# A change to a kernel

A Trainium2 kernel in raw Bass. Each change is traced through the code before it is run; then its result is given, and at the end why.

## The inputs

From the reference program:

~~~python
kernel_name = 'mk_gnn_ffn_d1_gnn_r8_44c12b'
~~~

The reference program's inputs, by name, type and shape:

~~~text
x: float32 [6250, 256]
src: int32 [106250]
dst: int32 [106250]
edge_type_400: int32 [106250]
L0_gnn_rel1: float32 [400, 256]
L0_gnn_W_in1: float32 [256, 256]
L0_gnn_W_out1: float32 [256, 256]
L0_gnn_W_loop1: float32 [256, 256]
L0_gnn_b1: float32 [256]
L0_gnn_rel2: float32 [400, 256]
L0_gnn_W_in2: float32 [256, 256]
L0_gnn_W_out2: float32 [256, 256]
L0_gnn_W_loop2: float32 [256, 256]
L0_gnn_b2: float32 [256]
L0_gnn_res: float32 [1]
L0_gnn_mu_w: float32 [256, 256]
L0_gnn_mu_b: float32 [256]
L0_ffn_Wr: float32 [256, 8]
L0_ffn_br: float32 [8]
L0_ffn_W1: float32 [8, 256, 512]
L0_ffn_b1: float32 [8, 512]
L0_ffn_W2: float32 [8, 512, 256]
L0_ffn_b2: float32 [8, 256]
L0_ffn_gamma: float32 [256]
L0_ffn_beta: float32 [256]
~~~

## The kernel

This version passes the check below. Parts that the changes do not touch are left out, as marked.

~~~python
from contextlib import ExitStack
import concourse.bass as bass
from concourse import mybir
ALU = mybir.AluOpType
ACT = mybir.ActivationFunctionType
F32 = mybir.dt.float32
I32 = mybir.dt.int32
U32 = mybir.dt.uint32
F32R = mybir.dt.float32r
AX_X = mybir.AxisListType.X
ds = bass.ds
P = 128
NODES, DIM = 6250, 256
DC = DIM // P
CHUNK = 2 * P
CHUNKS = -(-NODES // CHUNK)
# ... lines 17 to 20 left out
GROUP = 4
RING = 16
GROUPS_IN_RING = RING // GROUP
TILES_HALF = -(-HALF // (P * RING)) * RING
TILES = 2 * TILES_HALF
GROUPS = TILES // GROUP
STEPS = TILES // RING
WIN = 80
PAIRS = GROUPS // 2
# ... lines 30 to 37 left out
TYPE_ROWS = GROUPS // 2
# ... lines 39 to 49 left out
BUFS = 4
CAPACITY = float(-(-NODES * 5 // (4 * EXPERTS)))
def wait_past(eng, sem, value):
    if not isinstance(value, int) or value > 0:
        eng.wait_ge(sem, value)
def wait_apart(eng, sem, value, passed):
    if not isinstance(value, int) or value > 0:
        eng.wait_ge(sem, value)
        eng.sem_inc(passed, 1)
def over_chunks(eng, *stages, ring=2, deep=None):
    unroll = deep or ring
    def turn(c, step, q):
        for lag, stage in stages:
            if not isinstance(c, int) or 0 <= c - lag < CHUNKS:
# ... lines 64 to 67 left out
    last = max(lag for lag, _ in stages)
    apart = 2 if deep else 1 - -last // ring
# ... lines 70 to 74 left out
    for c in range(CHUNKS // unroll * unroll, CHUNKS + last):
        turn(c, c // unroll, c % unroll)
class Scope:
# ... lines 78 to 82 left out
        self.nc.clear_and_free_semaphores(self.sems)
        self.nc.all_engine_barrier()
    def sb(self, name, shape, dt=F32):
        return self.ctx.enter_context(self.nc.sbuf_tensor(f"{self.name}_{name}", shape, dt))
    def ps(self, name, shape, dt=F32):
        return self.ctx.enter_context(self.nc.psum_tensor(f"{self.name}_{name}", shape, dt))
    def sem(self, name):
        self.sems.append(self.nc.alloc_semaphore(f"{self.name}_{name}"))
        return self.sems[-1]
def parts(c):
    return LAST_PARTS if isinstance(c, int) and c == CHUNKS - 1 else 2
def width(c):
    return P * parts(c)
def rows_of(dram, c, n=2):
    return dram[ds(c * CHUNK, n * P), :].rearrange("(j p) d -> p j d", p=P)
def product(pe, out, a, b, first=True, last=True):
# ... lines 99 to 104 stand in the diff
    with ExitStack() as ctx:
        s = Scope(nc, ctx, "set")
        dst_i = s.sb("dst_i", [P, TILES], I32)
        types_i = s.sb("types_i", [P, 2 * GROUP * P], I32)
        real = s.sb("real", [P, TILES])
        reach = s.sb("reach", [P, 2, PAIRS])
        ends = s.sb("ends", [P, 2])
        spread = s.sb("spread", [P, 2, PAIRS])
        half_at = s.sb("half_at", [P, PAIRS])
        acc_at = s.sb("acc_at", [P, PAIRS])
        span = s.sb("span", [P, PAIRS])
        span_max = s.sb("span_max", [P, 1])
        x_rows = s.sb("x_rows", [P, BUFS, 2, DIM])
        e_rows = s.sb("e_rows", [P, BUFS, 2, DIM])
        stats = s.sb("stats", [P, BUFS, 2, 6])
        mv = s.sb("mv", [P, BUFS, 2, 2])
        rstd = s.sb("rstd", [P, BUFS, 2])
        tr = [s.ps(f"tr{b}", [P, DC, CHUNK]) for b in range(BUFS)]
# ... lines 123 to 146 left out
        passed = s.sem("passed")
        block = ctx.enter_context(nc.Block())
        @block.sync
        def _(sp):
# ... lines 151 to 162 left out
        def _(pool):
# ... lines 164 to 185 left out
        def _(dve):
            def lowest_and_highest(c, *place):
                if isinstance(c, int) and c == 1:
                    dve.wait_ge(tables, 1)
                    dve.scalar_tensor_tensor(real[:], K["dst"][:], float(FAR), K["dst"][:],
                                             ALU.is_lt, ALU.mult).then_inc(chain, 1)
                    dve.tensor_reduce(reach[:, 0], K["dst"][:].rearrange("p (g t) -> p g t", t=2 * GROUP), AX_X,
                                      ALU.min).then_inc(reached, 1)
                    dve.wait_ge(chain, 1)
                    dve.tensor_reduce(reach[:, 1], real[:].rearrange("p (g t) -> p g t", t=2 * GROUP), AX_X,
                                      ALU.max).then_inc(reached, 1)
            def of_all_rows(c, *place):
                if isinstance(c, int) and c == 5:
                    dve.wait_ge(reach_turned, 1)
                    for h, op in enumerate((ALU.min, ALU.max)):
                        dve.tensor_reduce(ends[0:PAIRS, h:h + 1], turned[0:PAIRS, h], AX_X, op).then_inc(ends_done, 1)
                    for h, sign in enumerate((-1.0, 1.0)):
                        dve.wait_ge(ends_done, h + 1)
                        dve.tensor_scalar(spread[0:PAIRS, h], K["ident"][0:PAIRS, 0:PAIRS], ends[0:PAIRS, h:h + 1], sign,
                                          ALU.mult, ALU.mult).then_inc(spread_done, 1)
            def edge_tables(c, *place):
                if not isinstance(c, int) or c != 3:
# ... lines 208 to 210 left out
                dve.tensor_tensor(K["dst_rel"][:].rearrange("p (g t) -> p g t", t=2 * GROUP),
                                  K["dst"][:].rearrange("p (g t) -> p g t", t=2 * GROUP),
                                  minus_gmin.unsqueeze(2).to_broadcast([P, PAIRS, 2 * GROUP]), ALU.add).then_inc(chain, 1)
                dve.tensor_tensor(acc_at[:], half_at[:], minus_gmin, ALU.subtract).then_inc(chain, 1)
# ... lines 215 to 226 left out
                dve.tensor_scalar(K["minus_type"][:], K["type_of"][:], -1.0, None, ALU.mult).then_inc(chain, 1)
                dve.tensor_copy(K["ident_r"][:], K["ident"][:]).then_inc(chain, 1)
            def moments(c, b, n):
# ... lines 230 to 233 left out
                for j in range(2):
                    wait_apart(dve, stats_done, 2 * c + 1 + j, passed)
                    dve.bn_aggr(mv[:, b, j], stats[:, b, j]).then_inc(mv_done, 1)
            def normalize(c, b, n):
# ... lines 238 to 240 left out
                for j in range(2):
                    ins = dve.tensor_scalar(e_rows[:, b, j], x_rows[:, b, j], mv[:, b, j, 0:1],
                                            rstd[:, b, j:j + 1], ALU.subtract, ALU.mult)
# ... lines 244 to 248 left out
        def _(pe):
            pe.wait_ge(consts, 9)
            def transpose(c, b, n):
                pe.wait_ge(emb_done, c + 1)
                wait_past(pe, copied, c + 1 - BUFS)
                for k in range(DC):
                    for j in range(2):
                        ins = pe.transpose(tr[b][:, k, j * P:(j + 1) * P],
                                           e_rows[:, b, j, k * P:(k + 1) * P], K["ident"][:])
                ins.then_inc(tr_done, 1)
            def turn_reach(c, *place):
                if isinstance(c, int) and c == 2:
# ... lines 261 to 264 left out
            def widen_ends(c, *place):
                if isinstance(c, int) and c == 2:
# ... lines 267 to 273 left out
        def _(act):
# ... lines 275 to 279 left out
            act.copy(K["dst"][:], dst_i[:]).then_inc(tables, 1)
            act.wait_ge(types_in, 16)
            act.copy(K["typ"][0:TYPE_ROWS], types_i[0:TYPE_ROWS]).then_inc(tables, 1)
            act.wait_ge(consts, 9)
            def copy(c, b, n):
                act.wait_ge(tr_done, c + 1)
                act.copy(columns(K, ds(c, 1)).rearrange("p o k n -> p (o k) n"), tr[b][:]).then_inc(copied, 1)
            def clear(c, b, n):
                act.copy(K["acc"][:, ds(c * CHUNK, CHUNK), :], K["zeros"][:]).then_inc(zeroed, 1)
                act.copy(K["deg"][:, ds(c * CHUNK, CHUNK)],
                         K["zeros"][:].rearrange("p n k -> p (n k)")[:, 0:CHUNK]).then_inc(zeroed, 1)
            over_chunks(act, (0, copy), (0, clear), ring=BUFS)
def over_groups(eng, *stages, rolled=False):
    def turn(i, q):
        for lag, stage in stages:
            step = i + (q - lag) // GROUPS_IN_RING
            g = GROUPS_IN_RING * i + q - lag
            if not isinstance(g, int) or 0 <= g < GROUPS:
                stage(g, (q - lag) % GROUPS_IN_RING, step)
    apart = 2 if rolled else STEPS
    for i in range(apart):
        for q in range(GROUPS_IN_RING):
            turn(i, q)
    if rolled:
        with eng.Fori(apart, STEPS) as i:
            for q in range(GROUPS_IN_RING):
                turn(i, q)
    for t in range(max(lag for lag, _ in stages)):
        turn(STEPS + t // GROUPS_IN_RING, t % GROUPS_IN_RING)
def phase_edges(nc, K, layer, nodes, rel, nodes_t, matrices):
    first = layer == 0
    with ExitStack() as ctx:
        s = Scope(nc, ctx, f"edge{layer}")
        rel_hi = s.sb("rel_hi", [P, RCHUNKS, DIM], F32R)
        rel_lo = s.sb("rel_lo", [P, FULL, DIM], F32R)
        pick = s.sb("pick", [P, P], F32R)
        hot = s.sb("hot", [P, 2, RCHUNKS, GROUP * P], F32R)
        w_raw = K["work"][:].rearrange("p a b f -> p (a b f)")
        xg = [w_raw.rearrange("p (t d) -> p t d", d=DIM), s.sb("xg", [P, RING // 2, DIM])[:]]
        rel_sb = xg[1][:, RING // 2 - RCHUNKS:, :]
        m_hi = s.sb("m_hi", [P, 2, GROUP, DIM + 2], F32R)
        m_lo = s.sb("m_lo", [P, 2, GROUP, DIM], F32R)
        sel = s.sb("sel", [P, GROUPS_IN_RING, GROUP * WIN + P - WIN], F32R)
        sums_sb = s.sb("sums_sb", [WIN, 2, DIM + 2])
        shifted = s.sb("shifted", [P, GROUP])
        win_base = s.sb("win_base", [P, 1])
        rg = [s.ps(f"rg{b}", [P, GROUP, DIM]) for b in range(2)]
        typ = [s.ps(f"typ{b}", [P, GROUP * P]) for b in range(2)]
# ... lines 328 to 333 stand in the diff
        rel_in = s.sem("rel_in")
# ... lines 335 to 340 stand in the diff
        hot_act = s.sem("hot_act")
        rel_done = s.sem("rel_done")
        rel_tile = s.sem("rel_tile")
        messages = s.sem("messages")
        hi_done = s.sem("hi_done")
        lo_done = s.sem("lo_done")
        filled = s.sem("filled")
        summed = s.sem("summed")
        sums_copied = s.sem("sums_copied")
        turned = s.sem("turned")
        added = s.sem("added")
        win_step = s.sem("win_step")
        win_selected = s.sem("win_selected")
        win_summed = s.sem("win_summed")
        win_added = s.sem("win_added")
        passed = s.sem("passed")
        matrices_in = s.sem("matrices_in")
        if first:
# ... lines 359 to 362 left out
        def _(sp):
# ... lines 364 to 368 left out
            if first:
                sp.wait_ge(rel_in, 48)
                for at in range(0, CHUNKS, 5):
                    chunks = slice(at, at + 5)
                    sp.dma_start(nodes_t[chunks].rearrange("c p f -> p c f"),
                                 columns(K, chunks).rearrange("p c k n -> p c (k n)")).then_inc(columns_out, 16)
            sp.wait_ge(messages, GROUPS - 2)
            for k, matrix in enumerate(matrices):
                sp.dma_start(w_raw[:, k * DC * DIM:(k + 1) * DC * DIM].rearrange("p (c m) -> p c m", c=DC),
                             matrix.rearrange("(c p) m -> p c m", p=P)).then_inc(matrices_in, 16)
            sp.wait_ge(matrices_in, 16 * len(matrices))
            if first:
                sp.wait_ge(columns_out, 16 * CHUNKS // 5)
        @block.gpsimd
        def _(pool):
            def gather(g, q, i):
                if isinstance(g, int) and g == GROUPS_IN_RING - 1:
                    pool.wait_ge(rel_split, 3)
                for t in range(GROUP):
                    if t < GROUP - 1:
                        wait_past(pool, rel_tile, (GROUP - 1) * (g - 2) + t + 1)
                    else:
# ... lines 391 to 403 stand in the diff
                    act.activation(hot[:, q % 2, c], typ[q % 2][:], ACT.Abs,
                                   bias=K["minus_type"][:, c:c + 1]).then_inc(distances, 1)
            def one_hot(g, q, i):
                for c in range(HOT_ACT):
                    act.wait_ge(distances, HOT_ACT * g + c + 1)
                    ins = act.activation(hot[:, q % 2, c], hot[:, q % 2, c].bitcast(F32), ACT.Relu,
                                         bias=1.0, scale=-1.0)
                ins.then_inc(hot_act, 1)
            def copy_sums(g, q, i):
                if q % 2 == 1:
                    act.wait_ge(summed, g // 2 + 1)
                    act.copy(sums_sb[:, q // 2], sums[q // 2][0:WIN, :]).then_inc(sums_copied, 1)
            def clear(c):
                if c == 0:
                    act.wait_ge(columns_out, 16 * CHUNKS // 5)
                act.copy(K["acc"][:, ds(ACC_W + c * CHUNK, CHUNK), :], K["zeros"][:]).then_inc(cleared, 1)
            def clear_one(g, q, i):
                if first and CLEAR_AT <= g < CLEAR_AT + CHUNKS:
                    clear(g - CLEAR_AT)
            def later(stage):
                def run(g, q, i):
                    if not isinstance(g, int) or g > 0:
# ... lines 426 to 430 left out
            with act.If(widest >= WIN):
                if first:
                    for c in range(CHUNKS):
                        clear(c)
                over_groups(act, (0, later(distance)), (2, high), (0, later(one_hot)), rolled=True)
            with act.Else():
                over_groups(act, (0, later(distance)), (2, high), (0, later(one_hot)), (3, copy_sums), (0, clear_one))
        @block.vector
        def _(dve):
            dve.memset(rel_sb[:, FULL, :], 0.0).then_inc(rel_zero, 1)
            dve.memset(sel[:].bitcast(F32), 0.0).then_inc(filled, 1)
            def one_hot(g, q, i):
                dve.wait_ge(distances, HOT_ACT * (g + 1))
                for c in range(HOT_ACT, RCHUNKS):
                    ins = dve.tensor_scalar(hot[:, q % 2, c], typ[q % 2][:], K["type_of"][:, c:c + 1], None,
                                            ALU.is_equal)
                ins.then_inc(hot_done, 1)
# ... lines 448 to 462 stand in the diff
            def add(b, base, acc_at):
                part = K["acc"][:, ds(acc_at, WIN), :]
                ins = dve.tensor_tensor(part, part, sums_t[b][:, 0:DC, :].rearrange("p k n -> p n k"), ALU.add)
                if first:
                    part = K["deg"][:, ds(base, WIN)]
                    ins = dve.tensor_tensor(part, part, sums_t[b][:, DC, :], ALU.add)
                return ins
            def short():
                def one_window(g, q, i):
                    select(sel_at(q, 0, GROUP * WIN).rearrange("p (t n) -> p t n", n=WIN),
                           K["dst_rel"][:, ds(GROUP * g, GROUP)])
                def add_window(g, q, i):
                    if q % 2 == 0:
                        return
                    p = g // 2
                    half_at = 0 if p < PAIRS // 2 else ACC_W
                    acc_at = dve.value_load(K["acc_at"][0:1, p:p + 1], min_val=half_at, max_val=half_at + ACC_W - WIN)
                    dve.wait_ge(turned, p + 1)
                    wait_past(dve, added, p)
# ... lines 482 to 488 stand in the diff
                    dve.wait_ge(cleared, CHUNKS)
                def pick_row(g, q, i):
                    if q % 2 == 0:
                        wait_past(dve, typ_done, g)
                        wait_past(dve, picked, 2 * i + q // 2)
                        dve.tensor_copy(pick[0:TYPE_ROWS], K["ident"][0:TYPE_ROWS, ds(2 * i + q // 2, 1)]
                                        .to_broadcast([TYPE_ROWS, P])).then_inc(picked, 1)
                def all_windows(g, q, i):
                    half_at = dve.value_load(K["half_at"][0:1, ds(2 * i + q // 2, 1)], min_val=0, max_val=ACC_W)
                    dve.memset(win_base[:], -float(WIN)).then_inc(win_step, 1)
                    with dve.Fori(0, WINDOWS) as w:
                        dve.wait_ge(win_step, g * (2 * WINDOWS + 1) + 2 * w + 1)
                        dve.tensor_scalar(win_base[:], win_base[:], float(WIN), None, ALU.add).then_inc(win_step, 1)
                        dve.wait_ge(win_step, g * (2 * WINDOWS + 1) + 2 * w + 2)
                        dve.tensor_scalar(shifted[:], K["dst"][:, ds(GROUP * g, GROUP)], win_base[:, 0:1], None,
                                          ALU.subtract).then_inc(win_step, 1)
                        dve.wait_ge(win_step, g * (2 * WINDOWS + 1) + 2 * w + 3)
                        select(sel_at(q, 0, GROUP * WIN).rearrange("p (t n) -> p t n", n=WIN),
# ... lines 507 to 513 stand in the diff
            dve.wait_ge(rel_in, 48)
            dve.tensor_copy(rel_hi[:], rel_sb).then_inc(rel_split, 1)
            dve.wait_ge(rel_split, 1)
            dve.tensor_tensor(rel_lo[:], rel_sb[:, 0:FULL, :], rel_hi[:, 0:FULL, :].bitcast(F32),
                              ALU.subtract).then_inc(rel_split, 1)
            dve.tensor_tensor(rel_hi[32:32 + REST, FULL, :], rel_sb[32:32 + REST, FULL, :],
                              rel_hi[32:32 + REST, FULL, :].bitcast(F32), ALU.subtract).then_inc(rel_split, 1)
            dve.memset(m_hi[:, :, :, DIM:].bitcast(F32), 0.0).then_inc(filled, 1)
            dve.wait_ge(filled, 2)
            dve.memset(m_hi[:, :, :, DIM:DIM + 1].bitcast(F32), 1.0).then_inc(filled, 1)
            widest = dve.value_load(K["span"][0:1, 0:1], min_val=0, max_val=2 * FAR)
            with dve.If(widest >= WIN):
                long()
            with dve.Else():
                short()
        @block.tensor
        def _(pe):
            def spread_types(g, q, i):
                if isinstance(g, int):
                    row = K["ident_r"][0:TYPE_ROWS, g // 2:g // 2 + 1].to_broadcast([TYPE_ROWS, P])
# ... lines 534 to 536 left out
                pe.matmul(typ[q % 2][:], row, K["typ"][0:TYPE_ROWS, q % 2 * GROUP * P:(q % 2 + 1) * GROUP * P],
                          start=True, stop=True).then_inc(typ_done, 1)
            def spread_later(g, q, i):
                if not isinstance(g, int) or g > 1:
                    spread_types(g, q, i)
            def relation_rows(g, q, i):
                if isinstance(g, int) and g == 0:
                    pe.wait_ge(rel_split, 3)
                    pe.wait_ge(filled, 3)
                pe.wait_ge(hot_done, g + 1)
                pe.wait_ge(hot_act, g + 1)
                for t in range(GROUP):
                    for c in range(RCHUNKS):
                        for part in (rel_hi, rel_lo) if c < FULL else (rel_hi,):
                            ins = pe.matmul(rg[q % 2][:, t, :], hot[:, q % 2, c, t * P:(t + 1) * P], part[:, c, :],
                                            start=(c == 0 and part is rel_hi), stop=(c == FULL))
                    if t < GROUP - 1:
                        ins.then_inc(rel_tile, 1)
# ... lines 555 to 562 stand in the diff
                                        stop=(q % 2 == 1 and t == GROUP - 1))
                    if q % 2 == 1:
                        ins.then_inc(summed, 1)
                def turn_over(g, q, i):
                    if q % 2 == 0:
                        return
                    pe.wait_ge(sums_copied, g // 2 + 1)
                    for k in range(DC):
                        ins = pe.transpose(sums_t[q // 2][:, k, :], sums_sb[:, q // 2, k * P:(k + 1) * P],
                                           K["ident"][0:WIN, 0:WIN])
                    if first:
                        ins = pe.transpose(sums_t[q // 2][:, DC, :],
                                           sums_sb[:, q // 2, DIM:DIM + 1].to_broadcast([WIN, P]),
                                           K["ident"][0:WIN, 0:WIN])
                    ins.then_inc(turned, 1)
                over_groups(pe, (4, one_window), (2, relation_rows), (0, spread_later), (4, turn_over))
            def long():
                def sum_window(q):
                    for k in range(DC):
                        for part in (m_hi, m_lo):
                            for t in range(GROUP):
                                ins = pe.matmul(sums_t[0][:, k, :], part[:, q % 2, t, k * P:(k + 1) * P],
                                                sel_at(q, t, WIN), start=(part is m_hi and t == 0),
                                                stop=(part is m_lo and t == GROUP - 1))
                    if first:
                        for t in range(GROUP):
                            ins = pe.matmul(sums_t[0][:, DC, :], K["ones_r"][:], sel_at(q, t, WIN),
# ... lines 590 to 596 stand in the diff
                        sum_window(q).then_inc(win_summed, 1)
                    pe.wait_ge(win_added, (g + 1) * WINDOWS + 1)
                    pe.sem_inc(summed, 1)
                over_groups(pe, (4, all_windows), (2, relation_rows), (0, spread_later), rolled=True)
            spread_types(0, 0, 0)
            spread_types(1, 1, 0)
            widest = pe.value_load(K["span"][0:1, 0:1], min_val=0, max_val=2 * FAR)
            with pe.If(widest >= WIN):
                long()
            with pe.Else():
                short()
def phase_dense(nc, K, layer, prev_t, next_t, next_rows, b, tail=None):
    first = layer == 0
    with ExitStack() as ctx:
        s = Scope(nc, ctx, f"dense{layer}")
        n_mat = 3 if first else 4
# ... lines 613 to 615 left out
        rows = work[:, 1].rearrange("p b (j d) -> p b j d", j=2)
# ... lines 617 to 622 left out
        tr = [s.ps(f"tr{k}", [P, 2, DIM]) for k in range(2)]
        own = lin if first else [s.ps(f"own{k}", [P, DC, CHUNK]) for k in range(2)]
# ... lines 625 to 628 left out
        halves = [slice(k * n_mat * DC * DIM // 2, (k + 1) * n_mat * DC * DIM // 2) for k in range(2)]
# ... lines 630 to 640 left out
        if first:
# ... lines 642 to 677 left out
        passed = s.sem("passed")
# ... lines 679 to 687 left out
        def low_part(eng, h, c, b):
            eng.wait_ge(scaled_hi, 2 * c + h + 1)
            wait_past(eng, lin_done, c - 1)
            eng.tensor_tensor(scaled[1][:, b, h], sums(h, c).rearrange("p n k -> p k n"),
                              scaled[0][:, b, h].bitcast(F32), ALU.subtract).then_inc(scaled_lo[h], 1)
        @block.sync
        def _(sp):
            def load(c, b, n, d, m):
# ... lines 696 to 698 left out
                if isinstance(c, int) and c == 3 and not first:
# ... lines 700 to 709 left out
            def store_rows(c, b, n, d, m):
                sp.wait_ge(rows_done, c + 1)
                sp.dma_start(rows_of(next_rows, c), rows[:, b]).then_inc(rows_out[b], 16)
            def store_x2(c, b, n, d, m):
# ... lines 714 to 716 left out
                sp.dma_start(rows_of(xl_dram, c, parts(c)), rows[:, b, 0:parts(c)]).then_inc(rows_out[b], 16)
            if first:
# ... lines 719 to 721 left out
            if not first:
                sp.wait_ge(route_in, 32)
            for k in range(2):
                times = (CHUNKS + 1 - k) // 2
                sp.wait_ge(rows_out[k], 16 * times)
                if first:
                    sp.wait_ge(t_out[k], 16 * times)
            if not first:
# ... lines 730 to 732 left out
        def _(pool):
            def previous_low(c, b, n, d, m):
                pool.wait_ge(prev_hi, c + 1)
                wait_past(pool, lin_done, c - 1)
                pool.tensor_tensor(prev_parts[1][:, b], prev[:, d], prev_parts[0][:, b].bitcast(F32),
                                   ALU.subtract).then_inc(prev_lo, 1)
            def scaled_low(c, b, n, d, m):
                low_part(pool, 1, c, b)
            if first:
# ... lines 742 to 745 left out
            def inverse_deviation(c, b, n, d, m):
                pool.wait_ge(mv_done, 2 * c + parts(c))
                wait_past(pool, rows_done, c - 1)
                at = slice(0, parts(c))
                pool.tensor_tensor(rstd[:, b, at], mv[:, b, at, 1], K["eps"][:, at], ALU.add).then_inc(rstd_done, 1)
                pool.tensor_tensor(minus_mean[:, b, at], mv[:, b, at, 0], minus_one[:, at], ALU.mult)\
# ... lines 752 to 756 left out
                pool.tensor_tensor(minus_mean[:, b, at], minus_mean[:, b, at], rstd[:, b, at], ALU.mult)\
                    .then_inc(centred, 1)
            def add_bias(c, b, n, d, m):
                if isinstance(c, int) and c == 0:
                    pool.wait_ge(mub_in, 16)
                pool.wait_ge(x_in[d], 16 * (m + 1))
                pool.tensor_tensor(xb[:, d], xb[:, d], mub_sb[:].unsqueeze(1).to_broadcast([P, 2, DIM]),
                                   ALU.add).then_inc(xb_done, 1)
            def h_low(c, b, n, d, m):
                pool.wait_ge(h_hi, c + 1)
                wait_past(pool, mu_done, c - 1)
                at = slice(0, width(c))
                pool.tensor_tensor(h_parts[1][:, b, :, at], h_t[:, b, :, at], h_parts[0][:, b, :, at].bitcast(F32),
                                   ALU.subtract).then_inc(h_lo, 1)
            over_chunks(pool, (0, previous_low), (4, inverse_deviation), (2, h_low), (2, add_bias), deep=DEEP)
        @block.vector
        def _(dve):
            def clamp(a, z):
                at = slice(a * CHUNK, z * CHUNK)
                dve.tensor_scalar(K["deg"][:, at], K["deg"][:, at], 1.0, None, ALU.max).then_inc(clamped, 1)
            if first:
                clamp(0, 2)
            def scale(c, b, n, d, m):
                if first:
                    if isinstance(c, int) and c in (0, 2):
# ... lines 782 to 784 left out
                for h in range(2):
                    dve.tensor_tensor(sums(h, c), sums(h, c), degrees(c).unsqueeze(2).to_broadcast([P, CHUNK, DC]),
                                      ALU.mult).then_inc(scaled_done, 1)
                if isinstance(c, int) and c == 1:
                    clamp(2, CHUNKS)
            def scaled_low(c, b, n, d, m):
                low_part(dve, 0, c, b)
                if not first:
                    low_part(dve, 1, c, b)
            def combine(c, b, n, d, m):
                dve.wait_ge(lin_done, c + 1)
                wait_past(dve, h_lo, c - 1)
                at = slice(0, width(c))
                dve.tensor_tensor(h_t[:, b, :, at], lin[b][:, :, at],
                                  degrees(c)[:, at].unsqueeze(1).to_broadcast([P, DC, width(c)]),
                                  ALU.mult).then_inc(normed, 1)
                dve.wait_ge(normed, c + 1)
                dve.tensor_tensor(h_t[:, b, :, at], h_t[:, b, :, at], own[b][:, :, at], ALU.add).then_inc(combined, 1)
            def residual(c, b, n, d, m):
                dve.wait_ge(tanh_done, DC * c + DC)
                at = slice(0, width(c))
                dve.scalar_tensor_tensor(h_t[:, b, :, at], h_t[:, b, :, at], K["res"][:, 0:1], prev[:, d, :, at],
                                         ALU.mult, ALU.add).then_inc(h_done, 1)
            def moments(c, b, n, d, m):
                dve.wait_ge(mu_done, c + 1)
                dve.wait_ge(xb_done, c + 1)
                at = slice(0, parts(c))
# ... lines 812 to 816 left out
                for j in range(parts(c)):
                    wait_apart(dve, stats_done, 2 * c + 1 + j, passed)
                    dve.bn_aggr(mv[:, b, j], stats[:, b, j]).then_inc(mv_done, 1)
            def columns_low(c, b, n, d, m):
                dve.wait_ge(cols_hi, c + 1)
                at = slice(0, width(c))
                dve.tensor_tensor(part(1, c)[:, :, at], tr[b][:, :, at], part(0, c)[:, :, at].bitcast(F32),
                                  ALU.subtract).then_inc(cols_lo, 1)
            def weights_low(c, *place):
                if isinstance(c, int) and c == 0:
                    for k, half in enumerate(halves):
                        dve.wait_ge(w_hi, k + 1)
                        dve.tensor_tensor(w[1][:].rearrange("p a c m -> p (a c m)")[:, half], w_raw[:, half],
                                          w[0][:].rearrange("p a c m -> p (a c m)")[:, half].bitcast(F32),
                                          ALU.subtract).then_inc(w_lo, 1)
            if first:
                over_chunks(dve, (1, weights_low), (3, residual), (1, scaled_low), (0, scale), deep=DEEP)
            else:
                over_chunks(dve, (0, weights_low), (4, moments), (2, residual), (0, scaled_low), (1, combine),
# ... lines 836 to 841 stand in the diff
                for h in range(2):
                    pe.wait_ge(scaled_lo[h], c + 1)
                if first:
                    wait_past(pe, tanh_done, 2 * c - 2)
                else:
                    wait_past(pe, combined, c - 1)
                at = slice(0, width(c))
                for o in range(DC):
                    cols = slice(o * P, (o + 1) * P)
                    for k in range(DC):
                        product(pe, own[b][:, o, at], [v[:, 2, k, cols] for v in w],
                                [v[:, b, k, at] for v in prev_parts], k == 0, not first and k == DC - 1)
                    for h in range(2):
                        for k in range(DC):
                            ins = product(pe, lin[b][:, o, at], [v[:, h, k, cols] for v in w],
                                          [v[:, b, h, k, at] for v in scaled], not first and h == 0 and k == 0,
                                          h == 1 and k == DC - 1)
                ins.then_inc(lin_done, 1)
            def to_rows(c, b, n, d, m):
                pe.wait_ge(h_done, c + 1)
                wait_past(pe, rows_done, c - 1)
                for j in range(parts(c)):
                    for k in range(DC):
                        ins = pe.transpose(tr[b][:, j, k * P:(k + 1) * P], h_t[:, b, k, j * P:(j + 1) * P],
# ... lines 866 to 875 left out
            def to_columns(c, b, n, d, m):
                pe.wait_ge(rows_done, c + 1)
                wait_past(pe, cols_lo, c - 1)
                for k in range(DC):
                    for j in range(parts(c)):
                        ins = pe.transpose(tr[b][:, k, j * P:(j + 1) * P], rows[:, b, j, k * P:(k + 1) * P],
                                           K["ident"][:])
                ins.then_inc(tr_done, 1)
            if first:
# ... lines 885 to 888 left out
        def _(act):
            act.dma_start(b_sb[:], b.rearrange("(c p) -> p c", p=P), allow_slow_non_contiguous=True).then_inc(b_in, 16)
            if not first:
                act.dma_start(mub_sb[:], mu_b.partition_broadcast(P)).then_inc(mub_in, 16)
            def matrices_high(c, *place):
                if isinstance(c, int) and c == 0:
                    for half in halves:
                        act.copy(w[0][:].rearrange("p a c m -> p (a c m)")[:, half], w_raw[:, half]).then_inc(w_hi, 1)
            def previous_high(c, b, n, d, m):
                act.wait_ge(prev_in[d], 16 * (m + 1))
                wait_past(act, lin_done, c - 1)
                act.copy(prev_parts[0][:, b], prev[:, d]).then_inc(prev_hi, 1)
            def first_previous_high(c, *place):
                if isinstance(c, int) and c == 0:
                    previous_high(c, *place)
            def later_previous_high(c, *place):
                if not isinstance(c, int) or c > 0:
                    previous_high(c, *place)
            def scaled_high(c, b, n, d, m):
                if not first:
                    wait_past(act, lin_done, c - 1)
                for h in range(2):
                    if first:
                        wait_apart(act, scaled_done, 2 * c + h + 1, act_passed)
                    act.copy(scaled[0][:, b, h], sums(h, c).rearrange("p n k -> p k n")).then_inc(scaled_hi, 1)
            def h_high(c, b, n, d, m):
                act.wait_ge(h_done, c + 1)
                wait_past(act, mu_done, c - 1)
                at = slice(0, width(c))
                act.copy(h_parts[0][:, b, :, at], h_t[:, b, :, at]).then_inc(h_hi, 1)
            def normalize(c, b, n, d, m):
# ... lines 920 to 922 left out
                for j in range(parts(c)):
                    ins = act.activation(rows[:, b, j], x2[:, d, j], ACT.Identity, bias=minus_mean[:, b, j:j + 1],
                                         scale=rstd[:, b, j:j + 1])
                ins.then_inc(rows_done, 1)
            def clear(c, b, n, d, m):
                for h in range(2):
                    wait_apart(act, scaled_lo[h], c + 1, act_passed)
                    act.copy(K["acc"][:, ds(h * ACC_W + c * CHUNK, CHUNK), :], K["zeros"][:]).then_inc(cleared, 1)
            def tanh(c, b, n, d, m):
                if isinstance(c, int) and c == 0:
                    wait_apart(act, b_in, 16, act_passed)
                if first:
# ... lines 935 to 939 left out
                at = slice(0, width(c))
                for o in range(DC):
                    act.activation(h_t[:, b, o, at], lin[b][:, o, at] if first else h_t[:, b, o, at], ACT.Tanh,
                                   bias=b_sb[:, o:o + 1]).then_inc(tanh_done, 1)
            def copy_rows(c, b, n, d, m):
                act.wait_ge(tr_done, c + 1)
                wait_past(act, rows_out[b], 16 * n)
                act.copy(rows[:, b, 0:parts(c)], tr[b][:, 0:parts(c)]).then_inc(rows_done, 1)
            def copy_columns(c, b, n, d, m):
                act.wait_ge(tr_done, c + 1)
                wait_past(act, cols_hi, c)
                whole = not isinstance(c, int) or (c + 1) * CHUNK <= NODES
                real = CHUNK if whole else NODES - c * CHUNK
                at = slice(0, width(c))
                for k in range(DC):
                    act.activation(cols[:, k, 0:real], tr[b][:, k, 0:real], ACT.Copy,
                                   accum_out=K["node_sums"][:, k, ds(c, 1)])
                act.copy(part(0, c)[:, :, at], tr[b][:, :, at]).then_inc(cols_hi, 1)
            if first:
# ... lines 959 to 963 left out
def phase_ffn(nc, K, x2_dram, xl_dram, W1, b1, W2, b2, gamma, beta, out):
    with ExitStack() as ctx:
# ... lines 966 to 978 left out
        w1 = [carve(TOP, DC, HID, part=area) for _ in range(2)]
# ... lines 980 to 1009 left out
        down = [s.ps(f"down{k}", [P, 2, DIM]) for k in range(2)]
# ... lines 1011 to 1041 left out
        passed = s.sem("passed")
# ... lines 1043 to 1045 left out
        def _(sp):
# ... lines 1047 to 1050 left out
            for k, e in enumerate(chosen):
# ... lines 1052 to 1054 left out
            for k, e in enumerate(chosen):
                sp.dma_start(w2_raw[:, k], W2[ds(e, 1)].rearrange("o (c p) d -> p (o c) d", p=P)).then_inc(experts_in, 16)
                sp.dma_start(b2_sb[:, k], b2[ds(e, 1)].rearrange("o d -> (o d)").partition_broadcast(P)).then_inc(experts_in, 16)
            def load(c, b, n):
                wait_past(sp, o_done, c - 1)
                at = slice(0, parts(c))
# ... lines 1061 to 1069 left out
        def _(pool):
            pool.wait_ge(small_in, 32)
            pool.wait_ge(weighted, 4)
            def add_bias(c, b, n):
                pool.wait_ge(rows_in[b], 32 * (n + 1))
                at = slice(0, parts(c))
                for v, k in ((xl, 2), (x2, 1)):
                    pool.tensor_tensor(v[:, b, at], v[:, b, at], affine[:, k].unsqueeze(1).to_broadcast([P, parts(c), DIM]),
                                       ALU.add).then_inc(biased, 1)
            def inverse_deviation(c, b, n):
                at = slice(0, parts(c))
# ... lines 1081 to 1087 left out
        def _(dve):
# ... lines 1089 to 1095 left out
            dve.tensor_copy(mean_b, mean[:].unsqueeze(2).to_broadcast([P, DC, P])).then_inc(mean_ready, 1)
            dve.wait_ge(logits_done, 1)
            link(dve.scalar_tensor_tensor(lg[:], route[:, 0:EXPERTS], 1.0 / NODES, K["br"][:], ALU.mult, ALU.add))
            def softmax(turn):
                link(dve.tensor_reduce(one[:, 0:1], lg[:], AX_X, ALU.max))
                dve.tensor_scalar(lg[:], lg[:], one[:, 0:1], None, ALU.subtract).then_inc(shifted, 1)
# ... lines 1102 to 1104 left out
                link(dve.tensor_scalar(rw[:], ex[:], one[:, 2:3], None, ALU.mult))
            softmax(1)
            link(dve.tensor_scalar(cap[:], rw[:], float(NODES), CAPACITY, ALU.mult, ALU.max))
            link(dve.reciprocal(cap[:], cap[:]))
            link(dve.scalar_tensor_tensor(lg[:], cap[:], CAPACITY, rw[:], ALU.mult, ALU.mult))
# ... lines 1110 to 1112 left out
            dve.tensor_tensor(lg[:, 0:1], top[:, 1:2], top[:, 0:1], ALU.subtract).then_inc(shifted, 1)
# ... lines 1114 to 1116 left out
            link(dve.tensor_tensor(w_top[:, 1:2], ex[:, 0:1], w_top[:, 0:1], ALU.mult))
            for k in range(TOP):
                for half in range(2):
                    dve.wait_ge(w1_hi, 2 * k + half + 1)
                    at = slice(half * HID // 2, (half + 1) * HID // 2)
                    dve.tensor_tensor(w1[1][:, k, :, at], w1_raw[:, k, :, at], w1[0][:, k, :, at].bitcast(F32),
                                      ALU.subtract).then_inc(w1_lo, 1)
            dve.wait_ge(experts_in, 64)
            for k in range(TOP):
                dve.tensor_scalar(w2_raw[:, k], w2_raw[:, k], w_top[:, k:k + 1], None, ALU.mult).then_inc(weighted, 1)
            dve.tensor_scalar(affine[:, 2], b2_sb[:, 0], w_top[:, 0:1], None, ALU.mult).then_inc(weighted, 1)
            dve.wait_ge(weighted, 3)
            dve.scalar_tensor_tensor(affine[:, 2], b2_sb[:, 1], w_top[:, 1:2], affine[:, 2], ALU.mult,
                                     ALU.add).then_inc(weighted, 1)
            def w2_low(c, *place):
                if isinstance(c, int) and c == 0:
                    dve.wait_ge(w2_split, 1)
                    dve.tensor_tensor(w2[1], w2_raw, w2[0].bitcast(F32), ALU.subtract).then_inc(w2_split, 1)
            def low(half):
                def stage(c, b, n):
                    dve.wait_ge(hid_hi, 2 * c + half + 1)
                    at = slice(half * U // 2, (half + 1) * U // 2)
                    to = slice(0, width(c))
                    dve.tensor_tensor(hid[1][:, b, at, to], full[:, half, :, to], hid[0][:, b, at, to].bitcast(F32),
                                      ALU.subtract).then_inc(hid_lo, 1)
                return stage
            def moments(c, b, n):
                dve.wait_ge(down_done, c + 1)
                dve.wait_ge(biased, 2 * c + 2)
                at = slice(0, parts(c))
                dve.tensor_tensor(y[:, b, at], down[b][:, at], xl[:, b, at], ALU.add).then_inc(y_done, 1)
# ... lines 1148 to 1150 left out
                for j in range(parts(c)):
                    wait_apart(dve, stats_done, 2 * c + 1 + j, passed)
                    dve.bn_aggr(mv[:, b, j], stats[:, b, j]).then_inc(mv_done, 1)
            def finish(c, b, n):
                dve.wait_ge(rstd_done, 2 * c + 2)
                at = slice(0, parts(c))
                for j in range(parts(c)):
                    dve.tensor_scalar(y[:, b, j], y[:, b, j], mv[:, b, j, 0:1], rstd[:, b, j:j + 1],
                                      ALU.subtract, ALU.mult).then_inc(z_done, 1)
                dve.wait_ge(z_done, 2 * c + parts(c))
                dve.tensor_tensor(y[:, b, at], y[:, b, at], affine[:, 0].unsqueeze(1).to_broadcast([P, parts(c), DIM]),
                                  ALU.mult).then_inc(g_done, 1)
                dve.wait_ge(g_done, c + 1)
                wait_past(dve, stored[b], 16 * n)
                dve.tensor_tensor(o[:, b, at], y[:, b, at], x2[:, b, at], ALU.add).then_inc(o_done, 1)
            over_chunks(dve, (2, moments), (0, low(0)), (2, finish), (0, low(1)), (0, w2_low))
        @block.tensor
        def _(pe):
            pe.wait_ge(mean_ready, 1)
# ... lines 1170 to 1175 stand in the diff
                        pe.wait_ge(w1_lo, u // (HC // 2) + 1)
                    wait_past(pe, gelu_done, U * c + u - 3)
                    for k in range(DC):
                        ins = product(pe, up[u % 4][:, 0:width(c)],
                                      [w[:, u // HC, k, (u % HC) * P:(u % HC + 1) * P] for w in w1],
                                      [K["ln_parts"][:, part, ds(c, 1), k, 0:width(c)].rearrange("p o n -> p (o n)")
                                       for part in range(2)],
                                      k == 0, k == DC - 1)
                    ins.then_inc(up_done, 1)
            def narrow(c, b, n):
                pe.wait_ge(hid_lo, 2 * c + 2)
                wait_past(pe, y_done, c - 1)
                if isinstance(c, int) and c == 0:
                    pe.wait_ge(w2_split, 2)
                for j in range(parts(c)):
                    for u in range(U):
                        ins = product(pe, down[b][:, j, :], [h[:, b, u, j * P:(j + 1) * P] for h in hid],
# ... lines 1193 to 1197 left out
        def _(act):
# ... lines 1199 to 1204 left out
            for k in range(TOP):
                act.wait_ge(w1_in[k], 16)
                for half in range(2):
                    at = slice(half * HID // 2, (half + 1) * HID // 2)
                    act.copy(w1[0][:, k, :, at], w1_raw[:, k, :, at]).then_inc(w1_hi, 1)
            act.wait_ge(b1_in, 16 * TOP)
            def w2_high(c, *place):
                if isinstance(c, int) and c == 0:
                    act.wait_ge(weighted, 2)
                    act.copy(w2[0], w2_raw).then_inc(w2_split, 1)
            def gelu(half):
                def stage(c, b, n):
                    wait_past(act, hid_lo, 2 * c + half - 1)
                    if isinstance(c, int) and c == 0:
# ... lines 1219 to 1225 left out
            def high(half):
                def stage(c, b, n):
                    act.wait_ge(gelu_done, U * c + (half + 1) * U // 2)
                    wait_past(act, down_done, c - 1)
                    to = slice(0, width(c))
                    act.copy(hid[0][:, b, half * U // 2:(half + 1) * U // 2, to], full[:, half, :, to]).then_inc(hid_hi, 1)
                return stage
            over_chunks(act, (0, gelu(0)), (0, high(0)), (0, gelu(1)), (0, high(1)), (0, w2_high))
def build(nc, a, out):
# ... lines 1235 to 1240 left out
    with ExitStack() as ctx:
        K = {}
# ... lines 1243 to 1250 left out
        at = -(-nc.sbuf_base // 32) * 32
# ... lines 1252 to 1256 left out
        keep("ident_r", [P, P], F32R)
# ... lines 1258 to 1265 left out
        with ExitStack() as edge_tables:
            for name, shape, dt in (("dst", [P, TILES], F32), ("dst_rel", [P, TILES], F32),
                                    ("acc_at", [P, PAIRS], I32),
                                    ("half_at", [P, PAIRS], I32), ("span", [P, 1], I32),
                                    ("src", [P, TILES], I32), ("typ", [P, 2 * GROUP * P], F32R)):
# ... lines 1271 to 1283 left out
def kernel(**inputs):
# ... lines 1285 to 1288 left out
    def by_tiles(v, fill):
        out = np.full((2, TILES_HALF * P), fill, v.dtype)
        out[:, :HALF] = v.reshape(2, HALF)
        return out.reshape(TILES, P)
# ... lines 1293 to 1307 left out
~~~

## The check

Each version is built for the chip and then run in the instruction-level simulator with its race detector on. The run must end, and the outputs must be finite and agree with the reference within bounds. A version can fail by a data race, a semaphore race, a deadlock, NaN or inf, wrong values, a read of memory that it has not written, or a refusal by the build. The simulator fills memory that was never written with NaN and refuses most reads of bytes that still belong to an earlier tile.

## Change 1, to the kernel above

~~~diff
--- before.py
+++ after.py
@@ -99,6 +99,9 @@
     pe.matmul(out, a[1], b[0], start=first, stop=False)
     pe.matmul(out, a[0], b[1], start=False, stop=False)
     return pe.matmul(out, a[0], b[0], start=False, stop=last)
+def keep_clock(pe, K, out, times):
+    for _ in range(times):
+        pe.matmul(out, K["ident_r"][:], K["ident_r"][:].unsqueeze(1).to_broadcast([P, 2, P]), start=True, stop=True)
 def columns(K, chunks):
     return K["acc"][:, ACC_W:, :].rearrange("p n k -> p (n k)").rearrange("p (c k n) -> p c k n", k=DC, n=CHUNK)[:, chunks]
 def phase_setup(nc, K, x, dst_tiles, src_tiles, res, emb, types):
@@ -328,6 +331,9 @@
         small = [s.ps(f"small{b}", [P, 512]) for b in range(2)]
         sums = [v[:, 0:DIM + 2] for v in small]
         sums_t = [v[:, 512 - (DC + 1) * WIN:].rearrange("p (k n) -> p k n", n=WIN) for v in small]
+        def tiles_of(g):
+            last = isinstance(g, int) and g == GROUPS - 1
+            return (slice(0, GROUP // 2), slice(GROUP // 2, GROUP)) if last else (slice(0, GROUP),)
         def sel_at(q, t, width):
             return sel[:, q, t * WIN:t * WIN + width]
         rel_zero = s.sem("rel_zero")
@@ -335,6 +341,7 @@
         rel_split = s.sem("rel_split")
         picked = s.sem("picked")
         typ_done = s.sem("typ_done")
+        last_in = s.sem("last_in")
         gathered = [s.sem(f"gathered{q}") for q in range(GROUPS_IN_RING)]
         hot_done = s.sem("hot_done")
         distances = s.sem("distances")
@@ -391,13 +398,15 @@
                         wait_past(pool, rel_done, g - 1)
                     at = K["src"][:, GROUP * g + t:GROUP * g + t + 1]
                     pool.indirect_dma_start(xg[q // 2][:, GROUP * (q % 2) + t, :], None, nodes,
-                                            bass.IndirectOffsetOnAxis(ap=at, axis=0)).then_inc(gathered[q], 16)
+                                            bass.IndirectOffsetOnAxis(ap=at, axis=0))\
+                        .then_inc(last_in if GROUP * g + t >= TILES - GROUP // 2 else gathered[q], 16)
             over_groups(pool, (0, gather))
         @block.scalar
         def _(act):
             def high(g, q, i):
-                act.wait_ge(messages, g + 1)
-                act.copy(m_hi[:, q % 2, :, 0:DIM], rg[q % 2][:]).then_inc(hi_done, 1)
+                for k, tiles in enumerate(tiles_of(g)):
+                    act.wait_ge(messages, g + k + 1)
+                    act.copy(m_hi[:, q % 2, tiles, 0:DIM], rg[q % 2][:, tiles]).then_inc(hi_done, 1)
             def distance(g, q, i):
                 act.wait_ge(typ_done, g + 1)
                 for c in range(HOT_ACT):
@@ -448,15 +457,23 @@
             def one_hot_later(g, q, i):
                 if not isinstance(g, int) or g > 0:
                     one_hot(g, q, i)
+            def product_of(q, tiles):
+                rows = xg[q // 2][:, GROUP * (q % 2) + tiles.start:GROUP * (q % 2) + tiles.stop, :]
+                dve.tensor_tensor(rg[q % 2][:, tiles], rows, rg[q % 2][:, tiles], ALU.mult).then_inc(messages, 1)
             def message(g, q, i):
-                at = slice(GROUP * (q % 2), GROUP * (q % 2 + 1))
-                dve.wait_ge(gathered[q], 16 * GROUP * (i + 1))
+                tiles = tiles_of(g)[0]
+                dve.wait_ge(gathered[q], 16 * GROUP * i + 16 * tiles.stop)
                 dve.wait_ge(rel_done, g + 1)
-                dve.tensor_tensor(rg[q % 2][:], xg[q // 2][:, at, :], rg[q % 2][:], ALU.mult).then_inc(messages, 1)
+                product_of(q, tiles)
+            def last_message(g, q, i):
+                if isinstance(g, int) and g == GROUPS - 1:
+                    dve.wait_ge(last_in, 16 * GROUP // 2)
+                    product_of(q, tiles_of(g)[1])
             def low(g, q, i):
-                dve.wait_ge(hi_done, g + 1)
-                dve.tensor_tensor(m_lo[:, q % 2], rg[q % 2][:], m_hi[:, q % 2, :, 0:DIM].bitcast(F32),
-                                  ALU.subtract).then_inc(lo_done, 1)
+                for k, tiles in enumerate(tiles_of(g)):
+                    dve.wait_ge(hi_done, g + k + 1)
+                    dve.tensor_tensor(m_lo[:, q % 2, tiles], rg[q % 2][:, tiles],
+                                      m_hi[:, q % 2, tiles, 0:DIM].bitcast(F32), ALU.subtract).then_inc(lo_done, 1)
             def select(out, dst):
                 return dve.tensor_tensor(out, K["node_iota"][:].unsqueeze(1).to_broadcast([P, GROUP, WIN]),
                                          dst.unsqueeze(2).to_broadcast([P, GROUP, WIN]), ALU.is_equal)
@@ -482,7 +499,7 @@
                     if first and p == PAIRS // 2:
                         dve.wait_ge(cleared, CHUNKS)
                     add(q // 2, acc_at - half_at, acc_at).then_inc(added, 1)
-                over_groups(dve, (2, message), (2, one_window), (4, add_window), (2, low), (0, one_hot_later))
+                over_groups(dve, (2, message), (2, one_window), (2, last_message), (4, add_window), (2, low), (0, one_hot_later))
             def long():
                 dve.sem_inc(win_added, 1)
                 if first:
@@ -507,7 +524,7 @@
                                shifted[:]).then_inc(win_selected, 1)
                         dve.wait_ge(win_summed, g * WINDOWS + w + 1)
                         add(0, w * WIN, half_at + w * WIN).then_inc(win_added, 1)
-                over_groups(dve, (0, pick_row), (2, message), (2, low), (0, one_hot_later), (3, all_windows),
+                over_groups(dve, (0, pick_row), (2, message), (2, last_message), (2, low), (0, one_hot_later), (3, all_windows),
                             rolled=True)
                 dve.wait_ge(win_added, GROUPS * WINDOWS + 1)
             one_hot(0, 0, 0)
@@ -555,8 +572,12 @@
                 ins.then_inc(rel_done, 1)
             def short():
                 def one_window(g, q, i):
+                    if g == GROUPS - 1:
+                        keep_clock(pe, K, rg[(q + 1) % 2][:, 0].rearrange("p (k n) -> p k n", n=P), 18)
                     pe.wait_ge(lo_done, g + 1)
                     for t in range(GROUP):
+                        if g == GROUPS - 1 and t == GROUP // 2:
+                            pe.wait_ge(lo_done, g + 2)
                         lhs = sel_at(q, t, P)
                         pe.matmul(sums[q // 2][:], lhs, m_hi[:, q % 2, t, :], start=(q % 2 == 0 and t == 0), stop=False)
                         ins = pe.matmul(sums[q // 2][:, 0:DIM], lhs, m_lo[:, q % 2, t, :], start=False,
@@ -590,7 +611,7 @@
                                             start=(t == 0), stop=(t == GROUP - 1))
                     return ins
                 def all_windows(g, q, i):
-                    wait_apart(pe, lo_done, g + 1, passed)
+                    wait_apart(pe, lo_done, g + len(tiles_of(g)), passed)
                     with pe.Fori(0, WINDOWS) as w:
                         pe.wait_ge(win_selected, g * WINDOWS + w + 1)
                         pe.wait_ge(win_added, g * WINDOWS + w + 1)
@@ -836,6 +857,7 @@
                             (6, columns_low), deep=DEEP)
         @block.tensor
         def _(pe):
+            keep_clock(pe, K, tr[0][:].rearrange("p j (k n) -> p (j k) n", n=P)[:, 0:2], 40 if first else 26)
             pe.wait_ge(w_lo, 2)
             def linear(c, b, n, d, m):
                 pe.wait_ge(prev_lo, c + 1)
@@ -1170,6 +1192,7 @@
             for k in range(DC):
                 ins = pe.matmul(route[:, 0:EXPERTS], mean_b[:, k], K["wr"][:, k], start=(k == 0), stop=(k == DC - 1))
             ins.then_inc(logits_done, 1)
+            keep_clock(pe, K, down[1][:, 0].rearrange("p (k n) -> p k n", n=P), 70)
             def widen(c, b, n):
                 for u in range(U):
                     if isinstance(c, int) and c == 0 and u % (HC // 2) == 0:
~~~

### Trace

1. Hunks in order.
 - `keep_clock`: dummy matmuls of `K["ident_r"]` into a caller's PSUM view [P,2,128], fp32.
 - `tiles_of(g)`: `(0:2, 2:4)` for the integer group GROUPS-1, otherwise `(0:4)`.
 - A new semaphore, `last_in`.
 - Gather: the last two tiles increment `last_in` in place of `gathered[3]`.
 - ACT `high`: loops over halves, touching `messages`, `m_hi`, `rg`, `hi_done`.
 - DVE `product_of`, `message`, `last_message`, `low`: halves of `rg`, `xg`, `m_lo`, with `messages` and `lo_done`.
 - Two stage lists gain `(2, last_message)`.
 - PE short `one_window`: 18 dummies into `rg[(q+1)%2][:,0]` and a second wait on `lo_done`.
 - PE long: waits `g + len(tiles_of(g))`.
 - Dense: 40 or 26 dummies into `tr[0]`. FFN: 70 dummies into `down[1][:,0]`.

2. `keep_clock` operands. Who writes `ident_r`? Setup runs `dve.tensor_copy(K["ident_r"][:], K["ident"][:])`, all 128 columns, dtype F32R. `Scope` ends with `all_engine_barrier()`, so every later phase sees it written. `keep("ident_r", [P, P], F32R)` stands before the `edge_tables` stack and is absent from that stack's list, so its storage is not one of the tables dropped after the edges. The body of `keep` is left out.
 The stationary operand is 128x128, the moving one is [P,2,128] with a zero middle step, 256 columns, and both are F32R. The output is 256 fp32 in PSUM, 1 KiB inside one bank, under the 512-column limit. The widths agree.

3. Gather counts. `GROUP * g + t >= TILES - GROUP // 2` holds for g = GROUPS-1 and t = 2, 3 only, because 4(GROUPS-1)+2 = TILES-2. `over_groups(pool, (0, gather))` is unrolled, so g is an integer and the comparison is plain Python.
 `last_in` ends at 32. `gathered[3]` ends at 64(STEPS-1)+32. The waits on the pool before each DMA are untouched.

4. `message` waits. First trip g=0, q=0, i=0: 0 + 16*4 = 64, as before. A middle trip: 64i+64, equal to the former `16*GROUP*(i+1)`. Last: turn(STEPS, 1) with lag 2 gives step = STEPS + (1-2)//4 = STEPS-1 and q=3, so the wait is 64(STEPS-1)+32.
 Could other DMAs meet that value early? It is the semaphore's whole total, so all increments must have arrived. The Trainium skill's DMA page warns that a partial count of several DMAs sharing a semaphore says nothing about which bytes landed; here neither wait is partial, since `last_in` is also awaited at its full 32.

5. Indices in `product_of`. For q=3 with slice 2:4: `xg[1][:, 6:8, :]`, inside its 8 rows. Slice 0:2 gives rows 4:6. `rg[1][:, 2:4]` has the same [P,2,256] shape. `last_message` has no `rel_done` wait of its own, but DVE already passed `rel_done >= GROUPS` in `message` of the same turn, so PE has finished all four tiles of `rg[1]`.

6. Bank question: do ACT and DVE now work in the same bank of `rg[1]` at once? `rg` is 4*256*4 = 4 KiB per partition, two banks; each half is 512 fp32 = 2 KiB, one bank. The tensors printed in this scope are `rg` 2x4 KiB, `typ` 2x2 KiB and `small` 2x2 KiB: 16 KiB exactly, all multiples of a bank, with `rg` first.
 ACT's copy of half 0 may overlap `last_message` on half 1: different banks. ACT's copy of half 1 may overlap DVE `low` of half 0: again different banks. Within one half the chain is `messages`, then `hi_done`, then `lo_done`. The split falls on the bank edge, so no collision arises.

7. Semaphore totals. `messages`: groups 0..GROUPS-2 give GROUPS-1; the last group gives GROUPS and GROUPS+1. ACT waits g+k+1 = GROUPS, then GROUPS+1. `hi_done` and `lo_done` follow the same count. All increments of each come from one engine, in its order. `sp.wait_ge(messages, GROUPS - 2)` still means groups through GROUPS-3 are multiplied, which frees `xg[0]` (q = 0, 1).

8. Could the new stage order deadlock? DVE turn GROUPS+1: `message`, `one_window`, `last_message`, `add_window(GROUPS-3)`, `low`.
 `last_message` needs only `last_in`, whose gathers wait for at most `rel_done >= GROUPS-2`; PE reaches that before `relation_rows(GROUPS-1)`.
 `add_window(GROUPS-3)` needs `turned`, which needs `sums_copied`. ACT does that copy at its turn GROUPS, ahead of `high(GROUPS-1)`. PE sums GROUPS-3 after `lo_done >= GROUPS-2`, given by DVE at turn GROUPS-1. No cycle. Were `last_message` placed after `low`, the second `hi_done` would never come; it is before it in both lists.

9. PE `one_window`, last trip: q=3, so the dummies write `rg[0][:, 0]`. Last users of `rg[0]` are ACT `high(GROUPS-2)` and DVE `low(GROUPS-2)`. PE's previous `one_window` waited `lo_done >= GROUPS-1`, and that count is reached only by `low(GROUPS-2)`, itself after `hi_done`. No relation rows follow. So the write is ordered after both readers, and nobody reads the bank later in this phase.
 The open accumulation of `sums[1]` began at q=2 with `start=True`; do the dummies' `start=True` clear its bits? The Trainium skill's PSUM page limits the clearing to the output's own 2 KiB bank × quadrants; `sums[1]` is in `small[1]`. It stays intact.

10. Tiles 0 and 1 are multiplied after `lo_done >= GROUPS`, tiles 2 and 3 after GROUPS+1. `m_hi` halves reach PE through ACT's `hi_done`, DVE's wait and `lo_done`. `sel` for q=3 is written by DVE `one_window` before either `low`. The overwrite of `m_hi[:, 1]` by `high(GROUPS-1)` remains behind `rel_done` for GROUPS-1, which PE issues after `one_window(GROUPS-3)`; MATMULs complete in program order.

11. The long branch. In `Fori`, g is not an integer, so `tiles_of` yields one slice and `last_message` emits nothing. With lag 2 the final group falls in the tail, turn(STEPS, 1), where g is a Python integer: `high`, `message`, `last_message` and `low` all split. PE `all_windows` with lag 4 has its last four groups in the tail too; g = GROUPS-1 waits GROUPS+1. Counts agree. DVE `all_windows` follows with lag 3, and `low` precedes it.

12. Dense. `tr[0]` is [P,2,256], one bank; the view merges j stride 256 with k stride 128 into four 128-blocks and takes two. The dummies are PE's first instructions after the phase barrier. Readers of `tr[0]` wait for `tr_done`, which follows later transposes from PE into the same tensor; those overwrite. No unordered reader.

13. FFN. `down[1][:, 0]` is written right after `logits_done`, while DVE may read `route[:, 0:EXPERTS]`. Does `route` lie in `down[1]`'s bank? The definition of `route` is left out. `down` is a full 2 KiB tensor of its own, and the printed lines show no alias. The later readers of `down[1]` wait for `down_done`, after `narrow` has rewritten it on the same engine. No conflict is shown.

14. Weighing. No fault follows from the printed lines. The riskiest new access is PE's write to `rg[0]` while the last group is still in flight, closed by `pe.wait_ge(lo_done, g + 1)` of the preceding `one_window`. Next is the split of `rg[1]`, closed by the halves being whole banks. What remains uncertain is the unseen place of `route`. The forecast is that the version runs to its end with correct values.

Verdict before the run: it passes the check (chance of passing: 88 in 100).

### Result

The version passed the check.

## Why change 1 passed

A near version failed with a data race:

~~~text
PsumBankConflict: PSUM bank conflict (core 0): Activation READ(edge0_rg1) and the earlier DVE WRITE(edge0_rg1) both use PSUM bank 3, partitions 0-31, and nothing orders them: the earlier instruction is DVE instruction #1419 and engine Activation is only synchronized with DVE instructions through #1417.
Prior Instruction I-11728 : DVE TensorTensor wait:S[edge0_last_in]>=16 out=[dt.float32@edge0_rg1_set+768:[[1024, 128], [1, 256]]] in=[dt.float32@edge0_xg_set+1792:[[2048, 128], [1, 256]], dt.float32@edge0_rg1_set+768:[[1024, 128], [1, 256]]] op=AluOpType.mult  update:S[edge0_messages]++1
[cut]
~~~

From that version to this one:

~~~diff
--- before.py
+++ after.py
@@ -334,5 +334,5 @@
         def tiles_of(g):
             last = isinstance(g, int) and g == GROUPS - 1
-            return (slice(0, GROUP - 1), slice(GROUP - 1, GROUP)) if last else (slice(0, GROUP),)
+            return (slice(0, GROUP // 2), slice(GROUP // 2, GROUP)) if last else (slice(0, GROUP),)
         def sel_at(q, t, width):
             return sel[:, q, t * WIN:t * WIN + width]
@@ -400,5 +400,5 @@
                     pool.indirect_dma_start(xg[q // 2][:, GROUP * (q % 2) + t, :], None, nodes,
                                             bass.IndirectOffsetOnAxis(ap=at, axis=0))\
-                        .then_inc(last_in if GROUP * g + t == TILES - 1 else gathered[q], 16)
+                        .then_inc(last_in if GROUP * g + t >= TILES - GROUP // 2 else gathered[q], 16)
             over_groups(pool, (0, gather))
         @block.scalar
@@ -468,5 +468,5 @@
             def last_message(g, q, i):
                 if isinstance(g, int) and g == GROUPS - 1:
-                    dve.wait_ge(last_in, 16)
+                    dve.wait_ge(last_in, 16 * GROUP // 2)
                     product_of(q, tiles_of(g)[1])
             def low(g, q, i):
@@ -577,5 +577,5 @@
                     pe.wait_ge(lo_done, g + 1)
                     for t in range(GROUP):
-                        if g == GROUPS - 1 and t == GROUP - 1:
+                        if g == GROUPS - 1 and t == GROUP // 2:
                             pe.wait_ge(lo_done, g + 2)
                         lhs = sel_at(q, t, P)
~~~

Group GROUPS-1 is split so that the Scalar engine can copy its first slice while the Vector engine multiplies the second, both in `rg[1]`. That overlap is where it could most easily have broken. It holds because `(slice(0, GROUP // 2), slice(GROUP // 2, GROUP))` cuts on a bank edge: a tile's 256 fp32 are 1 KiB, so two tiles fill one 2 KiB bank and the slices lie in banks 2 and 3.

The near version cut at `GROUP - 1`. Its first slice, tiles 0 to 2, ran from bank 2 into the first half of bank 3. Its `last_message` wrote 256 elements at `edge0_rg1_set+768`, the second half of bank 3. The Scalar read is likely the first copy in `high`: after `messages` reaches GROUPS it knows of the first product, but nothing orders it with the second. The bytes differ, the bank does not, and the message names "PSUM bank 3, partitions 0-31".

The rule comes from the message and from the Trainium skill's PSUM page: two engines on one bank and quadrant must be ordered, disjoint columns included. Within a slice, `messages`, `hi_done` and `lo_done` chain the three accesses.

On a chip. No chip run of this version is shown, and a pass in the simulator leaves that open.

The trace in hindsight. The forecast was right. Step 6 decided it: each half of `rg[1]` is 512 fp32, one 2 KiB bank, and "the split falls on the bank edge". The message's bank 3 for `rg1` agrees with its layout of `rg` first. Step 14 ranked the write to `rg[0]` above this split, while the near run failed at the split.

Step 13 rested on left-out lines, since the place of `route` is not printed; the pass settles that doubt for the simulator only. Step 2 inferred the lifetime of `ident_r` without the body of `keep`. Count the `long` branch of step 11 as not run.

To carry over. When a PSUM tile's work is split so that one engine starts on a slice while another still writes the next, turn the slice bounds into bytes and check that no bank holds parts of both slices, because disjoint columns are not enough.
